# A change to a kernel

A Trainium2 kernel in raw Bass. Each change is traced through the code before it is run; then its result is given, and at the end why.

## The inputs

The reference program's inputs, by name, type and shape:

~~~text
x: float32 [16, 128, 256]
ctx_1024: float32 [16, 128, 128]
fside_BxSx2_0: float32 [16, 128, 2]
L0_xattn_Wq: float32 [256, 256]
L0_xattn_Wkv: float32 [128, 512]
L0_xattn_Wout: float32 [256, 256]
L0_xattn_bout: float32 [256]
L0_ffn_gate_w: float32 [32, 256]
L0_ffn_w_gate_up: float32 [32, 256, 352]
L0_ffn_w_down: float32 [32, 176, 256]
L0_ffn_ws_gate_up: float32 [256, 704]
L0_ffn_ws_down: float32 [352, 256]
~~~

## The kernel

This version passes the check below. Parts that the changes do not touch are left out, as marked.

~~~python
from contextlib import ExitStack
import numpy as np
import concourse.bass as bass
from concourse import mybir
ALU = mybir.AluOpType
ACT = mybir.ActivationFunctionType
AX = mybir.AxisListType
F32 = mybir.dt.float32
F16 = mybir.dt.float16
U32 = mybir.dt.uint32
P = 128
NB, D, DC = 16, 256, 128
NH, HD = 32, 8
QUADS, SLOT = NH // 4, 32
DK = D // P
MAXROW = 3 * HD
SCALE = float(1.0 / np.sqrt(np.float32(HD)))
EPS = 1e-5
TWO_PI = 6.283185
BIG = 12582912.0
NE, INNER, TOPK, CAP = 32, 176, 6, 48
GROUPS, TOPG = 8, 3
SHARED = 2 * INNER
ROUTE_SCALE = 16.0
WUP = 64.0
RESIDENT = 10
IH = INNER // 2
T = NB * P
NPAIR, LANE = NE // 2, 64
COUNT_ACT = 4
class Batch:
    def __init__(self, half, par):
        self.half, self.par = half + par // 2, par % 2
        self.n = 2 * self.half + self.par
    def __add__(self, k):
        return Batch(self.half, self.par + k) if k >= 0 or self.par + k >= 0 else Batch(self.half - 1, self.par + k + 2)
def at_least(eng, sem, count):
    if not isinstance(count, int) or count > 0:
        eng.wait_ge(sem, count)
def build(nc, x, ctx_in, pos, wq, wkv, wout, bout, gate_w, w_gu, w_dn, ws_gu, ws_dn, out):
    with ExitStack() as es:
        def keep(name, shape, dt=F32):
            return es.enter_context(nc.sbuf_tensor(name, shape, dt))
        def sem(name):
            return es.enter_context(nc.semaphore(name))
        X = keep("X", [P, NB, D])
        identf = keep("identf", [P, P])
        st2 = keep("st2", [P, NB, 6])
        ring = Ring(nc, keep, sem, w_gu, w_dn)
# ... lines 50 to 53 left out
    def __init__(self, nc, keep, sem, w_gu, w_dn):
        gu = keep("ring_gu", [P, RESIDENT, 2, DK, 2 * INNER])
        dn = keep("ring_dn", [IH, RESIDENT, 2, 2, D])
        self.gu, self.dn = ([t[:, n] for n in range(RESIDENT)] for t in (gu, dn))
        self.pair_in = [sem(f"pair_in{n}") for n in range(RESIDENT)]
        self.sem = sem
        self.w_gu = w_gu.rearrange("e (c p) f -> p e c f", p=P)
        self.w_dn = w_dn.rearrange("e (p m) n -> p e m n", m=2)
    def more(self, memory):
        gu, dn = 2 * DK * 2 * INNER, 2 * 2 * D
        self.gu.append(memory[:, 0:gu].rearrange("p (e c f) -> p e c f", e=2, c=DK))
        self.dn.append(memory[0:IH, gu:gu + dn].rearrange("p (e m n) -> p e m n", e=2, m=2))
        self.pair_in.append(self.sem(f"pair_in{len(self.pair_in)}"))
    def load(self, eng, pair):
        place = pair % len(self.gu)
        for e in range(2):
            eng.dma_start(self.gu[place][:, e], self.w_gu[:, 2 * pair + e]).then_inc(self.pair_in[place], 16)
        eng.dma_start(self.dn[place], self.w_dn[:, 2 * pair:2 * pair + 2]).then_inc(self.pair_in[place], 16)
    def wait(self, eng, pair):
        eng.wait_ge(self.pair_in[pair % len(self.gu)], 48 * (1 + pair // len(self.gu)))
class Ahead:
    def __init__(self, nc, keep, sem, gate_w, ws_gu, ws_dn):
        self.gw = keep("gw", [NE, D])
        self.WSG = keep("WSG", [P, DK, 2, 2 * SHARED], F16)
        self.WSD = keep("WSD", [P, 3, D])
        self.zero = keep("zero", [P, D])
        self.gw_in, self.wsg_in, self.w2_in, self.zero_ok = sem("gw_in"), sem("wsg_in"), sem("w2_in"), sem("zero_ok")
        self.wsg_hi, self.wsg_lo = sem("wsg_hi"), sem("wsg_lo")
        self.sources = gate_w, ws_gu, ws_dn
    def load(self, eng, part, raw):
        gate_w, ws_gu, ws_dn = self.sources
        if part < DK:
            eng.dma_start(raw[:, part, :], ws_gu[part * P:part * P + P]).then_inc(self.wsg_in, 16)
        if part == DK:
            eng.dma_start(self.WSD[:, 0:2, :], ws_dn[0:2 * P].rearrange("(c p) n -> p c n", p=P)).then_inc(self.w2_in, 16)
        if part == DK + 1:
            eng.dma_start(self.WSD[0:SHARED - 2 * P, 2, :], ws_dn[2 * P:SHARED]).then_inc(self.w2_in, 16)
            eng.dma_start(self.gw[:, :], gate_w).then_inc(self.gw_in, 16)
    def split_hi(self, act, raw):
        act.wait_ge(self.wsg_in, 16 * DK)
        act.activation(self.WSG[:, :, 0, :], raw[:, :, :], ACT.Copy, scale=WUP).then_inc(self.wsg_hi, 1)
    def split_lo(self, dve, raw):
        dve.wait_ge(self.wsg_hi, 1)
        dve.scalar_tensor_tensor(out=self.WSG[:, :, 1, :], in0=raw[:, :, :], scalar=WUP, in1=self.WSG[:, :, 0, :],
                                 op0=ALU.mult, op1=ALU.subtract).then_inc(self.wsg_lo, 1)
    PARTS = DK + 2
def attention(nc, sem, X, identf, st2, ring, ahead, x, ctx_in, pos, wq, wkv, wout, bout):
    with ExitStack() as es:
        def sb(name, shape, dt=F32):
            return es.enter_context(nc.sbuf_tensor(name, shape, dt))
        POS = sb("POS", [P, NB, 2])
        WQ = sb("WQ", [P, DK, D])
        WKV = sb("WKV", [P, 2 * D])
        WO = sb("WO", [P, DK, D])
        BO = sb("BO", [P, D])
        identh = sb("identh", [P, P], F16)
        CT = [sb(f"CT{i}", [P, DC]) for i in range(2)]
        xn = sb("xn", [P, D])
        xcT = [sb(f"xcT{i}", [P, 3, P]) for i in range(2)]
        t1 = sb("t1", [P, 2 * D])
        t2 = sb("t2", [P, 2 * D])
        rot = sb("rot", [P, 2 * D])
        tokst = [sb(f"tokst{i}", [P, 2, NH, SLOT], F16) for i in range(2)]
        qst = [sb(f"qst{i}", [P, QUADS, P], F16) for i in range(2)]
        kT = sb("kT", [P, QUADS, P], F16)
        kz = [sb(f"kz{i}", [P, 4, QUADS, P], F16) for i in range(2)]
        V = [sb(f"V{i}", [P, NH, SLOT]) for i in range(2)]
        mx = [sb(f"mx{i}", [P, P], F16) for i in range(2)]
        mxs = [sb(f"mxs{i}", [8, P], F16) for i in range(2)]
        pw = [sb(f"pw{i}", [P, 4 * P]) for i in range(4)]
        OT = [sb(f"OT{i}", [P, 4, P]) for i in range(2)]
        rec = sb("rec", [P, 2, NH // 2])
        attn = sb("attn", [P, D])
        attnT = sb("attnT", [P, DK, P])
        st1 = sb("st1", [P, NB, 6])
        mv1 = sb("mv1", [P, NB, 2])
        rs1 = sb("rs1", [P, NB, 1])
        nb1 = sb("nb1", [P, NB, 1])
        ang = sb("ang", [P, 2, NB, 2, 2])
        turns = sb("turns", [P, 2, NB, 2, 2])
        raw_wsg = sb("raw_wsg", [P, DK, 2 * SHARED])
        RC = sb("RC", [P, NB, 4, 2])
        RS = sb("RS", [P, NB, 4, 2])
        bank = [es.enter_context(nc.psum_tensor(f"bank{i}", [P, 512], F32)) for i in range(8)]
        SB, STB, OB, M0, M1 = bank[0:2], bank[2:4], bank[4:6], bank[6], bank[7]
        x_in = [sem(f"x_in{i}") for i in range(4)]
        pos_in, w_in, bo_in = sem("pos_in"), sem("w_in"), sem("bo_in")
        ctx_in_s = [sem(f"ctx_in{i}") for i in range(2)]
        consts, consts2, kz_zero = sem("consts"), sem("consts2"), sem("kz_zero")
        mx_zero = sem("mx_zero")
        stat1, mv1_ok, std1, rs1_ok = sem("stat1"), sem("mv1_ok"), sem("std1"), sem("rs1_ok")
# ... lines 145 to 150 left out
        kz_in = [sem(f"kz_in{i}") for i in range(2)]
        v_mm, v_ok = sem("v_mm"), sem("v_ok")
        s_mm, max_ok, mxT_mm, mxs_ok = sem("s_mm"), sem("max_ok"), sem("mxT_mm"), sem("mxs_ok")
        mr_in = [sem(f"mr_in{i}") for i in range(2)]
        st_mm, exp_ok, pv_mm, OT_ok = sem("st_mm"), sem("exp_ok"), sem("pv_mm"), sem("OT_ok")
        ob_mm, rec_ok, attn_ok = sem("ob_mm"), sem("rec_ok"), sem("attn_ok")
        attnT_mm, attnT_ok, wo_mm, x1_ok, st2_ok = (sem(n) for n in ("attnT_mm", "attnT_ok", "wo_mm", "x1_ok", "st2_ok"))
        xr = x.rearrange("b p d -> p b d")
        def periods(eng, period):
            for n in range(-3, 2):
                period(Batch(n // 2, n % 2))
            with eng.Fori(0, 5) as i:
                for u in range(2):
                    period(Batch(i, 2 + u))
            for n in range(12, NB + 1):
                period(Batch(n // 2, n % 2))
        def inside(b, lo=0, hi=NB - 1):
            return not isinstance(b.n, int) or lo <= b.n <= hi
        def split(eng, m):
# ... lines 170 to 174 left out
            for w in (1, 0):
# ... lines 176 to 184 left out
                a = (1 + w) * HD
                eng.tensor_copy(tokst[m.par][:, w, :, a:a + HD], hi).then_inc(tokst_ok, 1)
        block = es.enter_context(nc.Block())
        @block.sync
        def _(sp):
            sp.dma_start(POS[:, :, :], pos.rearrange("b p a -> p b a")).then_inc(pos_in, 16)
            for c in range(4):
                sp.dma_start(X[:, 4 * c:4 * c + 4, :], xr[:, 4 * c:4 * c + 4, :]).then_inc(x_in[c], 16)
                if c == 0:
                    sp.dma_start(CT[0][:, :], ctx_in[0]).then_inc(ctx_in_s[0], 16)
                    sp.dma_start(WQ[:, :, :], wq.rearrange("(c p) n -> p c n", p=P)).then_inc(w_in, 16)
                    sp.dma_start(WKV[:, :], wkv).then_inc(w_in, 16)
                    sp.dma_start(WO[:, :, :], wout.rearrange("(c p) n -> p c n", p=P)).then_inc(w_in, 16)
                    sp.dma_start(BO[:, :], bout.rearrange("(a n) -> a n", a=1).broadcast_to([P, D])).then_inc(bo_in, 16)
            def period(b):
                m1, m4 = b + 1, b + 4
                if inside(m1):
                    if isinstance(b.n, int) and b.n < 1:
                        sp.wait_ge(kz_zero, 2)
                        sp.wait_ge(kT_ok, m1.n + 1)
                    else:
                        sp.wait_ge(exp_ok, QUADS * b.n)
                    for j in range(4):
                        sp.dma_start(kz[m1.par][32 * j:32 * j + 32, j, :, :],
                                     kT[32 * j:32 * j + 32, :, :]).then_inc(kz_in[m1.par], 16)
                for g in (1, 3, 5, 7):
                    who, half = (b, (g + 3) // 2) if g < 5 else (m1, (g - 5) // 2)
                    if inside(who):
                        k = 4 * who.n + half
                        sp.wait_ge(mxs_ok, k + 1)
                        sp.dma_start(qst[who.par][MAXROW:P:SLOT, 2 * half:2 * half + 2, :],
                                     mxs[half % 2][:, :]).then_inc(mr_in[half % 2], 16)
                    if g == 1 and inside(m4):
                        at_least(sp, xcT_mm, m4.n - 1)
                        sp.wait_ge(consts, 2)
                        sp.dma_start(CT[m4.par][:, :], ctx_in[m4.n]).then_inc(ctx_in_s[m4.par], 16)
            periods(sp, period)
        @block.gpsimd
        def _(pool):
            pool.memset(identf[:, :], 0.0).then_inc(consts, 1)
            pool.memset(identh[:, :], 0.0).then_inc(consts, 1)
            pool.wait_ge(consts, 2)
            for m in (identf, identh):
                pool.affine_select(out=m[:, :], in_=m[:, :], compare_op=ALU.not_equal, fill=1.0, base=0,
                                   pattern=[[-1, P]], channel_multiplier=1).then_inc(consts2, 1)
            for i in range(2):
                pool.memset(tokst[i][:, :, :, MAXROW:SLOT], 0.0).then_inc(consts2, 1)
            pool.wait_ge(consts2, 4)
            for i in range(2):
                pool.memset(tokst[i][:, 1, :, MAXROW:MAXROW + 1], 1.0).then_inc(consts2, 1)
            for i in range(2):
                pool.memset(V[i][:, :, HD + 1:SLOT], 0.0).then_inc(consts, 1)
                pool.memset(V[i][:, :, HD:HD + 1], 1.0).then_inc(consts, 1)
            pool.memset(ahead.zero[:, :], 0.0).then_inc(ahead.zero_ok, 1)
            for i in range(2):
                pool.memset(kz[i][:, :, :, :], 0.0).then_inc(kz_zero, 1)
            def add_bias(m):
                at_least(pool, xn_ok, m.n + 1)
                pool.tensor_tensor(X[:, m.n, :], X[:, m.n, :], BO[:, :], ALU.add).then_inc(x_biased, 1)
            pool.wait_ge(bo_in, 16)
            def period(b):
                if inside(b + 3):
                    add_bias(b + 3)
                    if not (isinstance(b.n, int) and b.n == -3):
                        split(pool, b + 3)
            periods(pool, period)
        @block.scalar
        def _(act):
            act.wait_ge(turn_s, 5)
            act.activation(ang[:, :, :, :, :], turns[:, :, :, :, :], ACT.Sin, scale=TWO_PI).then_inc(sin_s, 1)
            def std(a, e, k):
                act.wait_ge(mv1_ok, 2 * k + 2)
                act.activation(rs1[:, a:e, 0], nb1[:, a:e, 0], ACT.Sqrt).then_inc(std1, 1)
            std(0, 4, 0)
            def norm(m):
                act.wait_ge(rs1_ok, 2 if isinstance(m.n, int) and m.n < 4 else 4)
                at_least(act, xcT_mm, m.n)
                act.activation(xn[:, :], X[:, m.n, :], ACT.Identity, bias=nb1[:, m.n, :],
                               scale=rs1[:, m.n, :]).then_inc(xn_ok, 1)
            def evac_xcT(m):
                at_least(act, xcT_mm, m.n + 1)
                at_least(act, v_mm, m.n - 1)
                act.copy(xcT[m.par][:, :, :], M1[:, 0:3 * P].rearrange("p (c t) -> p c t", c=3)).then_inc(xcT_ok, 1)
            norm(Batch(0, 0))
            def period(b):
                m1, m2, m3, m4, o = b + 1, b + 2, b + 3, b + 4, b + -1
                for g in range(QUADS):
                    if inside(b):
                        act.wait_ge(st_mm, QUADS * b.n + g + 1)
                        at_least(act, pv_mm, QUADS * b.n + g - 3)
                        act.activation(pw[g % 4][:, :], STB[g % 2][:, :], ACT.Exp, scale=SCALE).then_inc(exp_ok, 1)
                    if g == 0 and inside(m1):
                        at_least(act, v_mm, m1.n + 1)
                        at_least(act, pv_mm, QUADS * b.n)
                        act.copy(V[m1.par][:, :, 0:HD], M0[:, 0:D].rearrange("p (h d) -> p h d", d=HD)).then_inc(v_ok, 1)
                    if g == 0 and inside(m3):
                        evac_xcT(m3)
                    if g == 1 and inside(m1):
                            at_least(act, qstT_mm, m1.n + 1)
                            at_least(act, st_mm, QUADS * b.n)
                            act.copy(qst[m1.par][:, :, :], M0[:, :].bitcast(F16).rearrange("p (q t) -> p q t", q=QUADS)).then_inc(qst_ok, 1)
                    if g == 2 and inside(o):
                        evac_OT(o, 1)
                    if g == 4 and inside(m4):
                        norm(m4)
                    if g == 4 and isinstance(b.n, int) and b.n == -1:
                        std(4, NB, 1)
                    if g in (3, 6) and isinstance(b.n, int) and b.n < 2:
                        ring.load(act, 2 * (b.n + 3) + g // 6)
                    if g in (3, 6) and isinstance(b.n, int) and 12 <= b.n < 12 + ahead.PARTS // 2:
                        ahead.load(act, 2 * (b.n - 12) + g // 6, raw_wsg)
                    if g == 7 and isinstance(b.n, int) and b.n == 14:
                        ahead.split_hi(act, raw_wsg)
                    if g == 5 and inside(b):
                        evac_OT(b, 0)
                    if g == 5 and inside(o):
                        act.wait_ge(attnT_mm, o.n + 1)
                        at_least(act, wo_mm, o.n)
                        act.copy(attnT[:, :, :], M0[:, D:2 * D].rearrange("p (c t) -> p c t", c=DK)).then_inc(attnT_ok, 1)
                    if g == 6 and inside(m2):
                        at_least(act, kstT_mm, m2.n + 1)
                        if inside(m1):
                            act.wait_ge(kz_in[m1.par], 64 * (m1.half + 1))
                        act.copy(kT[:, :, :], M1[:, :].bitcast(F16).rearrange("p (q t) -> p q t", q=QUADS)).then_inc(kT_ok, 1)
            def evac_OT(m, half):
                act.wait_ge(pv_mm, QUADS * m.n + 4 * half + 4)
                at_least(act, ob_mm, 2 * m.n + half - 1)
                act.copy(OT[half][:, :, :], OB[half][:, :].rearrange("p (q t) -> p q t", q=4)).then_inc(OT_ok, 1)
            periods(act, period)
        @block.vector
        def _(dve):
            freq = [float(np.float32(10000.0) ** np.float32(-f / 2)) for f in range(2)]
            dve.wait_ge(pos_in, 16)
            for f in range(2):
                for c in range(2):
                    dve.tensor_scalar(turns[:, c, :, :, f], POS[:, :, :], freq[f] / (2 * np.pi), 0.25 * c,
                                      ALU.mult, ALU.add).then_inc(turn_s, 1)
            for i in range(2):
                dve.memset(mx[i][:, :], 0.0).then_inc(mx_zero, 1)
            dve.wait_ge(turn_s, 4)
            dve.tensor_scalar(ang[:, :, :, :, :], turns[:, :, :, :, :], BIG, BIG, ALU.add, ALU.subtract).then_inc(rope_tab, 1)
            dve.wait_ge(rope_tab, 1)
            dve.tensor_tensor(turns[:, :, :, :, :], turns[:, :, :, :, :], ang[:, :, :, :, :], ALU.subtract).then_inc(turn_s, 1)
            def statistics(a, e, k):
# ... lines 329 to 338 left out
                if k == 0:
# ... lines 340 to 342 left out
                    for r in range(2):
                        dve.tensor_copy(RC[:, :, :, r], cos)
                        dve.tensor_scalar(RS[:, :, :, r], sin, -1.0 if r == 0 else 1.0, None, ALU.mult).then_inc(rope_tab, 1)
                dve.wait_ge(std1, k + 1)
                dve.reciprocal(rs1[:, a:e, 0], rs1[:, a:e, 0]).then_inc(rs1_ok, 1)
                dve.wait_ge(rs1_ok, 2 * k + 1)
                dve.scalar_tensor_tensor(out=nb1[:, a:e, 0], in0=mv1[:, a:e, 0], scalar=-1.0, in1=rs1[:, a:e, 0],
                                         op0=ALU.mult, op1=ALU.mult).then_inc(rs1_ok, 1)
            statistics(0, 4, 0)
            dve.wait_ge(mx_zero, 2)
            dve.wait_ge(rope_tab, 3)
            def rope_cos(m):
                at_least(dve, qk_mm, m.n + 1)
                at_least(dve, rot_ok[0], m.n)
                o1 = t1[:, :].rearrange("p (x a) -> p x a", a=8)
                rc = RC[:, m.n].rearrange("p a r -> p (a r)").unsqueeze(1).broadcast_to([P, 2 * NH, 8])
                dve.tensor_tensor(o1, M1[:, :].rearrange("p (x a) -> p x a", a=8), rc, ALU.mult)
            def rope_sin(m):
                qk = M1[:, :].rearrange("p (x a r) -> p x a r", a=4, r=2)
                o2 = t2[:, :].rearrange("p (x a r) -> p x a r", a=4, r=2)
                for r in range(2):
                    rs = RS[:, m.n, :, r].unsqueeze(1).broadcast_to([P, 2 * NH, 4])
                    ins = dve.tensor_tensor(o2[:, :, :, r], qk[:, :, :, 1 - r], rs, ALU.mult)
                ins.then_inc(rope_ok, 1)
            def row_max(m, u):
                dve.wait_ge(s_mm, QUADS * m.n + u + 1)
                if not (isinstance(m.n, int) and 4 * m.n + u // 2 < 2):
                    dve.wait_ge(mxT_mm, 4 * m.n + u // 2 - 1)
                dve.tensor_reduce(mx[u // 2 % 2][:, u % 2:8:2], SB[u % 2][:, :].rearrange("p (j t) -> p j t", j=4),
                                  axis=AX.X, op=ALU.max, negate=True).then_inc(max_ok, 1)
            def evac_max(m, half):
                k = 4 * m.n + half
                dve.wait_ge(mxT_mm, k + 1)
                at_least(dve, mr_in[half % 2], 16 * (2 * m.n + half // 2))
                dve.tensor_copy(mxs[half % 2][:, :], SB[1][0:8, 0:P // 2].bitcast(F16)).then_inc(mxs_ok, 1)
            def normalise(m, half):
                at_least(dve, ob_mm, 2 * m.n + half + 1)
                ob = OB[half][:, :].rearrange("p (h s) -> p h s", s=SLOT)
                at_least(dve, attn_ok, 2 * m.n + half)
                dve.reciprocal(rec[:, half, :], ob[:, :, HD]).then_inc(rec_ok, 1)
                at_least(dve, attnT_mm, m.n)
                dve.wait_ge(rec_ok, 2 * m.n + half + 1)
                dve.tensor_tensor(attn[:, half * P:half * P + P].rearrange("p (h d) -> p h d", d=HD), ob[:, :, 0:HD],
                                  rec[:, half, :].unsqueeze(2).broadcast_to([P, NH // 2, HD]), ALU.mult).then_inc(attn_ok, 1)
            def period(b):
                m1, m3, o = b + 1, b + 3, b + -1
                for g in range(QUADS):
                    if g == 7 and inside(o):
                        dve.wait_ge(wo_mm, o.n + 1)
                        dve.wait_ge(x_biased, o.n + 1)
                        dve.tensor_tensor(X[:, o.n, :], M0[:, 0:D], X[:, o.n, :], ALU.add).then_inc(x1_ok, 1)
                    if g == 3 and inside(m3):
                        rope_cos(m3)
                    if g % 2 == 1:
                        who, half = (b, (g + 3) // 2) if g < 5 else (m1, (g - 5) // 2)
                        if inside(who):
                            evac_max(who, half)
                    who, u = (b, g + 5) if g < 3 else (m1, g - 3)
                    if inside(who):
                        row_max(who, u)
                    if g == 7 and inside(o):
                        dve.wait_ge(x1_ok, o.n + 1)
                        dve.wait_ge(rope_tab, 3)
                        dve.bn_stats(st2[:, o.n, :], X[:, o.n, :]).then_inc(st2_ok, 1)
                    if g == 0 and inside(o):
                        normalise(o, 0)
                    if g == 3 and inside(o):
                        normalise(o, 1)
                    if g == 4 and inside(m3):
                        rope_sin(m3)
                    if g == 4 and isinstance(b.n, int) and b.n == -3:
                        split(dve, m3)
                    if g == 4 and isinstance(b.n, int) and b.n == -2:
                        statistics(4, NB, 1)
                    if g == 7 and isinstance(b.n, int) and b.n == 15:
                        ahead.split_lo(dve, raw_wsg)
            periods(dve, period)
        @block.tensor
        def _(pe):
            pe.wait_ge(consts2, 2)
            def transpose_xc(m):
                at_least(pe, xn_ok, m.n + 1)
                pe.wait_ge(ctx_in_s[m.par], 16 * (m.half + 1))
                at_least(pe, rope_ok, m.n)
                at_least(pe, kT_ok, m.n - 1)
                for c in range(DK):
                    pe.transpose(M1[:, c * P:c * P + P], xn[:, c * P:c * P + P], identf[:, :])
                pe.transpose(M1[:, DK * P:DK * P + P], CT[m.par][:, :], identf[:, :]).then_inc(xcT_mm, 1)
            def project_k(m):
                at_least(pe, xcT_ok, m.n + 1)
                pe.matmul(M1[:, D:2 * D], xcT[m.par][:, DK, :], WKV[:, 0:D], start=True, stop=True)
            def project_q(m):
                for c in range(DK):
                    ins = pe.matmul(M1[:, 0:D], xcT[m.par][:, c, :], WQ[:, c, :], start=(c == 0), stop=(c == DK - 1))
                ins.then_inc(qk_mm, 1)
            def transpose_q(m):
                at_least(pe, tokst_ok, 2 * m.n + 2)
                at_least(pe, v_ok, m.n + 1)
                for q in range(QUADS):
                    ins = pe.transpose(M0[:, q * 64:q * 64 + 64].bitcast(F16), tokst[m.par][:, 0, 4 * q:4 * q + 4, :], identh[:, :])
                ins.then_inc(qstT_mm, 1)
            def transpose_k(m):
                at_least(pe, tokst_ok, 2 * m.n + 1)
                at_least(pe, rope_ok, min(m.n + 2, NB) if isinstance(m.n, int) else m.n + 2)
                for q in range(QUADS):
                    ins = pe.transpose(M1[:, q * 64:q * 64 + 64].bitcast(F16), tokst[m.par][:, 1, 4 * q:4 * q + 4, :], identh[:, :])
                ins.then_inc(kstT_mm, 1)
            def project_v(m):
                at_least(pe, x1_ok, m.n - 2)
                pe.matmul(M0[:, 0:D], xcT[m.par][:, DK, :], WKV[:, D:2 * D], start=True, stop=True).then_inc(v_mm, 1)
            def logits_q(m, u):
                if u == 0:
                    at_least(pe, qst_ok, m.n + 1)
                    pe.wait_ge(kz_in[m.par], 64 * (m.half + 1))
                at_least(pe, max_ok, QUADS * m.n + u - 1)
                if u % 2:
                    at_least(pe, mxs_ok, 4 * m.n + u // 2)
                pe.matmul(SB[u % 2][:, :], qst[m.par][:, u, :], kz[m.par][:, :, u, :], start=True, stop=True).then_inc(s_mm, 1)
            def transpose_max(m, half):
                pe.wait_ge(max_ok, QUADS * m.n + 2 * half + 2)
                pe.transpose(SB[1][:, 0:P // 2].bitcast(F16), mx[half % 2][:, :], identh[:, :]).then_inc(mxT_mm, 1)
            def logits_k(m, g):
                at_least(pe, exp_ok, QUADS * m.n + g - 1)
                if g % 2 == 0:
                    half = g // 2
                    pe.wait_ge(mr_in[half % 2], 16 * (2 * m.n + half // 2 + 1))
                for j in range(4):
                    ins = pe.matmul(STB[g % 2][:, j * P:j * P + P], kz[m.par][:, j, g, :], qst[m.par][:, g, :],
                                    start=True, stop=True)
                ins.then_inc(st_mm, 1)
            def weigh_values(m, g):
                pe.wait_ge(exp_ok, QUADS * m.n + g + 1)
                if isinstance(m.n, int) and m.n == 0 and g == 0:
                    pe.wait_ge(consts, 6)
                if g == 0:
                    at_least(pe, v_ok, m.n + 1)
                if g % 4 == 0:
                    at_least(pe, attn_ok, 2 * m.n + g // 4 - 1)
                for j in range(4):
                    ins = pe.matmul(OB[g // 4][32 * j:32 * j + 32, (g % 4) * P:(g % 4) * P + P], V[m.par][:, 4 * g + j, :],
                                    pw[g % 4][:, j * P:j * P + P], start=True, stop=True, tile_position=(0, 32 * j))
                ins.then_inc(pv_mm, 1)
            def transpose_outputs(m, half):
                pe.wait_ge(OT_ok, 2 * m.n + half + 1)
                for q in range(4):
                    ins = pe.transpose(OB[half][:, q * P:q * P + P], OT[half][:, q, :], identf[:, :])
                ins.then_inc(ob_mm, 1)
            def transpose_attn(m):
                pe.wait_ge(attn_ok, 2 * m.n + 2)
                pe.wait_ge(qst_ok, min(m.n + 3, NB) if isinstance(m.n, int) else m.n + 3)
                for c in range(DK):
                    ins = pe.transpose(M0[:, D + c * P:D + c * P + P], attn[:, c * P:c * P + P], identf[:, :])
                ins.then_inc(attnT_mm, 1)
            def project_out(m):
                pe.wait_ge(attnT_ok, m.n + 1)
                for c in range(DK):
                    ins = pe.matmul(M0[:, 0:D], attnT[:, c, :], WO[:, c, :], start=(c == 0), stop=(c == DK - 1))
                ins.then_inc(wo_mm, 1)
            pe.wait_ge(w_in, 48)
            def period(b):
                m1, m2, m3, o = b + 1, b + 2, b + 3, b + -1
                for g in range(QUADS):
                    if inside(b):
                        logits_k(b, g)
                    if g % 2 == 1:
                        who, half = (b, (g + 3) // 2) if g < 5 else (m1, (g - 5) // 2)
                        if inside(who):
                            transpose_max(who, half)
                    who, u = (b, g + 5) if g < 3 else (m1, g - 3)
                    if inside(who):
                        logits_q(who, u)
                    if g == 0 and inside(m1):
                        project_v(m1)
                    who, q = (b, g - 2) if g else (o, QUADS - 2)
                    if g % 2 == 0 and inside(who):
                        weigh_values(who, q)
                        weigh_values(who, q + 1)
                    if g == 0 and inside(m3):
                        transpose_xc(m3)
                    if g == 1 and inside(m1):
                        transpose_q(m1)
                    if g == 1 and inside(m3):
                        project_k(m3)
                    if g == 2 and inside(m3):
                        project_q(m3)
                    if g == 3 and inside(o):
                        transpose_outputs(o, 1)
                    if g == 4 and inside(o):
                        transpose_attn(o)
                    if g == 5 and inside(m2):
                        transpose_k(m2)
                    if g == 6 and inside(o):
                        project_out(o)
                    if g == 7 and inside(b):
                        transpose_outputs(b, 0)
            periods(pe, period)
def mixture(nc, sem, X, identf, st2, ring, ahead, out):
    G4, R = 4, CAP // 4
    FC = [(0, 128), (128, 128), (256, SHARED - 256)]
    SPLIT = [(c, a, b) for c in range(DK) for a, b in ((0, 0), (0, 1), (1, 0))]
    COUNTED = [r for n in range(R - COUNT_ACT) for r in (n, n + R - COUNT_ACT) if n < COUNT_ACT or r == n]
    AHEAD = 3
    HB = 6
    H_STORED = [16 * len(range(i, NB // 2, HB // 2)) for i in range(HB // 2)]
    ROW = D + NE
    with ExitStack() as es:
        def sb(name, shape, dt=F32):
            return es.enter_context(nc.sbuf_tensor(name, shape, dt))
        table = nc.dram_tensor("table", (T, ROW), F32, kind="Internal").ap()
        gw, WSG, WSD, zero, gw_in, w2_in = ahead.gw, ahead.WSG, ahead.WSD, ahead.zero, ahead.gw_in, ahead.w2_in
        odd = nc.dram_tensor("odd", (T + CAP, D), F32, kind="Internal").ap()
# ... lines 554 to 600 left out
        bank = [es.enter_context(nc.psum_tensor(f"mbank{i}", [P, 512], F32)) for i in range(8)]
        GU, TB, LG = bank[0:4], bank[5:7], bank[7]
        DN = bank[4], bank[7]
        XB = bank[5], bank[0], bank[6], bank[1]
        EB, YB, ET = bank[0:3], bank[3:5], bank[5:7]
# ... lines 606 to 622 left out
        def product(c):
            return (ac_ok, c + 1) if c < 9 else (ac3_ok, c - 8)
        def tiles(k, half=None):
            a = 4 * k + (2 * half if half else 0)
            return range(a, a + (4 if half is None else 2))
        def place_rows(eng, copy, r):
            eng.wait_ge(xb_mm, r + 1)
            for c in range(DK):
                ins = copy(xbT[:, c, 0:NE * CAP].rearrange("p (e g r) -> p r g e", e=NE, g=G4)[:, r],
                           XB[r % 4][:, c * P:c * P + P].rearrange("p (g e) -> p g e", g=G4))
            ins.then_inc(xb_ok[r % 2], 1)
# ... lines 634 to 637 left out
        def _(sp):
            for j in range(NB // 2):
                sp.wait_ge(h_ok, 2 * j + 2)
                i = j % (HB // 2)
                sp.dma_start(table[2 * j * P:2 * j * P + 2 * P, 0:D].rearrange("(b p) d -> p b d", p=P),
                             h[:, 2 * i:2 * i + 2, :]).then_inc(h_in[i], 16)
            sp.wait_ge(ahead.zero_ok, 1)
            sp.dma_start(out[T:T + CAP, :], zero[0:CAP, :]).then_inc(zero_in, 16)
            sp.dma_start(odd[T:T + CAP, :], zero[0:CAP, :]).then_inc(zero_in, 16)
            sp.dma_start(odd[0:T, :].rearrange("(b p) d -> p b d", p=P), zero[:, :].unsqueeze(1).broadcast_to([P, NB, D])).then_inc(zero_in, 16)
            sp.wait_ge(wt_ok, 1)
            sp.dma_start(table[:, D:ROW].rearrange("(b p) e -> p b e", p=P), wt[:, :, :]).then_inc(wt_in, 16)
            for k in range(4):
                if k == 3:
                    sp.wait_ge(up_mm, 12)
                    ring.load(sp, RESIDENT)
                sp.wait_ge(ro_ok, 4 * k + 4)
                sp.dma_start(out[512 * k:512 * k + 512, :].rearrange("(b p) d -> p b d", p=P), X[:, 4 * k:4 * k + 4, :]).then_inc(ro_in, 16)
            sp.wait_ge(ro_in, 16 * 4)
            ring.load(sp, RESIDENT + 1)
            for k in range(RESIDENT + 2, NPAIR):
                sp.wait_ge(y_mm, k - RESIDENT - 1)
                ring.load(sp, k)
        @block.gpsimd
        def _(pool):
# ... lines 663 to 665 left out
            pool.affine_select(out=tri[:, 0:P], in_=tri[:, 0:P], compare_op=ALU.is_ge, fill=0.0, base=0,
                               pattern=[[1, P]], channel_multiplier=-1).then_inc(mc2_ok, 1)
            pool.iota(io8[:, :], [[1, GROUPS]], base=0, channel_multiplier=0, allow_small_or_imprecise_dtypes=True).then_inc(mc2_ok, 1)
            pool.iota(io32[:, :], [[1, NE]], base=0, channel_multiplier=0, allow_small_or_imprecise_dtypes=True).then_inc(mc2_ok, 1)
            pool.iota(io64[:, :], [[0, 2], [1, LANE]], base=0, channel_multiplier=0, allow_small_or_imprecise_dtypes=True).then_inc(mc2_ok, 1)
            pool.memset(xbT[:, :, NE * CAP:], 0.0).then_inc(mc2_ok, 1)
            pool.iota(pcol[:, :], [[0, 1]], base=0, channel_multiplier=1, allow_small_or_imprecise_dtypes=True).then_inc(mc2_ok, 1)
            for g in range(G4):
                rows = slice(NE * g, NE * g + NE)
                pool.wait_ge(mc2_ok, 7 + 2 * g)
                pool.iota(thr[rows, :], [[1, R]], base=R * g, channel_multiplier=0, allow_small_or_imprecise_dtypes=True).then_inc(mc2_ok, 1)
                pool.iota(own[rows, :], [[1, NE]], base=0, channel_multiplier=-1, allow_small_or_imprecise_dtypes=True).then_inc(mc2_ok, 1)
            def gated(k, f):
                n = FC[f][1]
                pool.wait_ge(sg_ok, 3 * k + f + 1)
                pool.tensor_tensor(ac[k % 2][0:n, f, :], ac[k % 2][0:n, f, :], sg[(3 * k + f) % 2][0:n, :], ALU.mult).then_inc(ac_ok, 1)
            def residual(k, half=None):
                for m in tiles(k, half):
                    pool.wait_ge(dn_ok, m + 1)
                    pool.tensor_tensor(X[:, m, :], X[:, m, :], ro[m % 2][:, :], ALU.add).then_inc(ro_ok, 1)
            def gather(i):
                for n in range(3 * i, 3 * i + 3):
                    pool.wait_ge(toki_ok, n + 1)
                    r = COUNTED[n]
                    pool.indirect_dma_start(xg[:, r, :], None, table[:, :], bass.IndirectOffsetOnAxis(ap=toki[:, r:r + 1], axis=0)
                                            ).then_inc(xg_in[r], 16)
# ... lines 692 to 725 left out
        def _(act):
# ... lines 727 to 731 left out
            def norm(m):
                at_least(act, hT_mm, m - HB + 1)
                at_least(act, h_in[m % HB // 2], 16 * (m // HB))
                act.activation(h[:, m % HB, :], X[:, m, :], ACT.Identity, bias=nb2[:, m:m + 1],
                               scale=rs2[:, m:m + 1]).then_inc(h_ok, 1)
            def hi(m):
                act.wait_ge(hT_mm, m + 1)
                act.copy(hT[:, 0, :, m * P:m * P + P], TB[m % 2][:, 0:D].rearrange("p (c t) -> p c t", c=DK)).then_inc(hT_hi, 1)
            for m in range(NB + AHEAD):
                if m < NB:
# ... lines 742 to 755 left out
            def shared_rows(k, half=None):
                for m in tiles(k, half):
                    act.wait_ge(dn_mm, m + 1)
                    at_least(act, ro_ok, m - 1)
                    act.copy(ro[m % 2][:, :], DN[m % 2][:, 0:D]).then_inc(dn_ok, 1)
            def count(n):
                r = R - COUNT_ACT + n
                if n == 0:
                    act.wait_ge(cum_ok, 4)
                    act.wait_ge(cnt_ok, 1)
                else:
                    act.wait_ge(cnt_act, n)
                act.activation(junk2, cum[:, :], ACT.Sign, bias=thr_half[:, r:r + 1], scale=-1.0,
                               accum_out=tok[:, r:r + 1]).then_inc(cnt_act, 1)
# ... lines 770 to 796 left out
            def evac_eaT(k):
                act.wait_ge(eaT_mm, k + 1)
                at_least(act, y_mm, k - 1)
                act.copy(eaT[k % 2][:, :, :], ET[k % 2][0:IH, 0:2 * P].rearrange("p (m q) -> p m q", m=2)).then_inc(eaT_ok, 1)
            for k in range(NPAIR):
                act.wait_ge(eup_mm, k + 1)
# ... lines 803 to 810 left out
        def _(dve):
            done = [0]
            def step(ins):
                done[0] += 1
                ins.then_inc(route, 1)
                dve.wait_ge(route, done[0])
# ... lines 817 to 821 left out
            dve.wait_ge(std2, 1)
            dve.reciprocal(rs2[:, :], rs2[:, :]).then_inc(rs2_ok, 1)
            dve.wait_ge(rs2_ok, 1)
            dve.scalar_tensor_tensor(out=nb2[:, :], in0=mv2[:, :, 0], scalar=-1.0, in1=rs2[:, :],
                                     op0=ALU.mult, op1=ALU.mult).then_inc(rs2_ok, 1)
            dve.wait_ge(gwT_hi, 1)
            dve.scalar_tensor_tensor(out=gwT[:, 1], in0=TB[0][:, 0:DK * NE].rearrange("p (c e) -> p c e", c=DK), scalar=WUP,
                                     in1=gwT[:, 0], op0=ALU.mult, op1=ALU.subtract).then_inc(gwT_ok, 1)
            def evac_logits(k):
                dve.wait_ge(lgT_mm, k + 1)
                at_least(dve, lg_mm, k - 1)
                dve.tensor_scalar(sg[k % 2][0:NE, :], DN[0][0:NE, :], 1 / WUP, None, ALU.mult).then_inc(lgT_ok, 1)
            for m in range(NB):
                rows, part = TB[m % 2][:, 0:D].rearrange("p (c t) -> p c t", c=DK), slice(m * P, m * P + P)
# ... lines 836 to 859 left out
            step(dve.tensor_reduce(smx[:, :], sc[:, :, :], axis=AX.X, op=ALU.max))
            dve.tensor_tensor(sc[:, :, :], sc[:, :, :], smx[:, :].unsqueeze(2).broadcast_to([P, NB, NE]), ALU.subtract).then_inc(sc_ok, 1)
            dve.wait_ge(ex_ok, 1)
            step(dve.tensor_reduce(ssum[:, :], ex[:, :, :], axis=AX.X, op=ALU.add))
            step(dve.reciprocal(smx[:, :], ssum[:, :]))
            dve.scalar_tensor_tensor(out=wt[:, :, :], in0=ex[:, :, :], scalar=ROUTE_SCALE,
                                     in1=smx[:, :].unsqueeze(2).broadcast_to([P, NB, NE]), op0=ALU.mult, op1=ALU.mult).then_inc(wt_ok, 1)
            for m in range(NB):
                ins = dve.max(gv[:, m, :], ex[:, m, :])
# ... lines 869 to 873 left out
            def mask(k):
                to = chosen if k == 0 else eq[k % 3]
                done[0] += 1
                dve.tensor_tensor(to[:, :, :], io32[:, :].unsqueeze(1).broadcast_to([P, NB, NE]),
                                  eih[:, :, k].unsqueeze(2).broadcast_to([P, NB, NE]), ALU.is_equal).then_inc(route, 1)
            mask(0)
            mask(1)
# ... lines 881 to 909 left out
            for f in range(3):
                n = FC[f][1]
                dve.wait_ge(sg_ok, 9 + f + 1)
                dve.tensor_tensor(ac[1][0:n, f, :], ac[1][0:n, f, :], sg[(9 + f) % 2][0:n, :], ALU.mult).then_inc(ac3_ok, 1)
            own_r = own[:, :].unsqueeze(1).broadcast_to([P, R, NE])
            dve.tensor_tensor(tw[:, :, 0, :], own_r, tok[:, :].unsqueeze(2).broadcast_to([P, R, NE]), ALU.mult)
            for r in range(1, R, 2):
                place_rows(dve, dve.tensor_copy, r)
            for r in range(R):
                dve.wait_ge(xg_in[r], 16)
            dve.tensor_tensor(tw[:, :, 1, :], own_r, xg[:, :, D:ROW], ALU.mult).then_inc(tw_ok, 1)
            def places():
                dve.wait_ge(tw_mm, 1)
                step(dve.tensor_copy(twp[:, :, :], LG[:, 0:2 * NE].rearrange("p (a e) -> p a e", a=2)))
                step(dve.tensor_scalar(inv[:, :], twp[0:CAP, 0, :], float(T), pcol[:, :], ALU.is_ge, ALU.mult))
                dve.tensor_tensor(dst[:, :], inv[:, :], twp[0:CAP, 0, :], ALU.add)
                for w in range(2):
                    rows = slice(LANE * w, LANE * w + LANE)
                    step(dve.tensor_copy(wpair[rows, :], twp[rows, 1, w:NE:2]))
            def weighted(k):
                dve.wait_ge(y_mm, k + 1)
                for w in range(2):
                    at_least(dve, add_in[w], 16 * (k - 2))
                dve.tensor_scalar(ys[k % 3][:, :], YB[k % 2][:, 0:D], wpair[:, k:k + 1], None, ALU.mult).then_inc(ys_ok, 1)
            for k in range(NPAIR):
                dve.wait_ge(es_ok, k + 1)
                at_least(dve, eaT_mm, k - 1)
                dve.tensor_tensor(ea[k % 2][:, :, :], EB[k % 3][:, INNER:2 * INNER].rearrange("p (q m) -> p m q", m=2),
                                  es_[k % 2][:, :, :], ALU.mult).then_inc(ea_ok, 1)
                if k == 0:
                    places()
# ... lines 941 to 952 left out
            def logits(k):
                pe.wait_ge(hT_ok, 4 * k + 4)
                at_least(pe, lgT_ok, k)
                for i, (c, a, b) in enumerate(SPLIT):
                    ins = pe.matmul(DN[0][0:NE, :], gwT[:, a, c, :], hT[:, b, c, 512 * k:512 * k + 512],
                                    start=(i == 0), stop=(i == len(SPLIT) - 1))
                ins.then_inc(lgT_mm, 1)
            def turn_logits(k):
                pe.wait_ge(lgT_ok, k + 1)
                for m in range(4 * k, 4 * k + 4):
                    ins = pe.transpose(LG[:, m * NE:m * NE + NE], sg[k % 2][0:NE, (m - 4 * k) * P:(m - 4 * k) * P + P], identf[0:NE, 0:NE])
                ins.then_inc(lg_mm, 1)
# ... lines 965 to 978 left out
            def up(k, f):
                i, (a, n) = 3 * k + f, FC[f]
                at_least(pe, sg_ok, i - 1)
                for w in range(2):
                    for j, (c, u, v) in enumerate(SPLIT):
                        ins = pe.matmul(GU[2 * (i % 2) + w][0:n, :], WSG[:, c, u, w * SHARED + a:w * SHARED + a + n],
                                        hT[:, v, c, 512 * k:512 * k + 512], start=(j == 0), stop=(j == len(SPLIT) - 1))
                ins.then_inc(up_mm, 1)
# ... lines 987 to 996 left out
            def cumulate(c):
                at_least(pe, cum_ok, c - 1)
                for i in range(4):
                    ins = pe.matmul(TB[c % 2][:, i * P:512], chosen4[:, 4 * c + i, :, :], tri[:, 0:512 - i * P], start=(i == 0), stop=(i == 3))
                ins.then_inc(cum_mm, 1)
# ... lines 1002 to 1030 left out
            def tokens_weights():
                pe.wait_ge(tw_ok, 1)
                pe.wait_ge(dn_ok, NB)
                for r in range(R):
                    ins = pe.matmul(LG[:, 0:2 * NE], place[:, r, :], tw[:, r, :, :], start=(r == 0), stop=(r == R - 1))
                ins.then_inc(tw_mm, 1)
# ... lines 1037 to 1047 left out
            def pair_turn(k):
                pe.wait_ge(ea_ok, k + 1)
                at_least(pe, eaT_ok, k - 1)
                for m in range(2):
                    ins = pe.transpose(ET[k % 2][0:IH, m * P:m * P + P], ea[k % 2][:, m, :], identf[:, :])
                ins.then_inc(eaT_mm, 1)
# ... lines 1054 to 1077 left out
_INS = ["x", "ctx_1024", "fside_BxSx2_0", "L0_xattn_Wq", "L0_xattn_Wkv", "L0_xattn_Wout", "L0_xattn_bout",
        "L0_ffn_gate_w", "L0_ffn_w_gate_up", "L0_ffn_w_down", "L0_ffn_ws_gate_up", "L0_ffn_ws_down"]
def kernel(**inputs):
# ... lines 1081 to 1084 left out
    for name in _INS:
        a = np.ascontiguousarray(inputs[name])
        arrays[f"in_{name}"] = a
        args.append(nc.dram_tensor(f"in_{name}", a.shape, F32, kind="ExternalInput").ap())
    out = nc.dram_tensor("out", (T + CAP, D), F32, kind="ExternalOutput").ap()
# ... lines 1090 to 1093 left out
~~~

## The check

Each version is built for the chip and then run in the instruction-level simulator with its race detector on. The run must end, and the outputs must be finite and agree with the reference within bounds. A version can fail by a data race, a semaphore race, a deadlock, NaN or inf, wrong values, a read of memory that it has not written, or a refusal by the build. The simulator fills memory that was never written with NaN and refuses most reads of bytes that still belong to an earlier tile. The race detector takes semaphore waits and drains, with what follows from them, as order. Queue order serves between TensorE's matmuls and transposes, except in the row-tile case below; on another engine it does not order a compute instruction's write after an earlier compute instruction's read, whatever the distance. It also counts as data races, when nothing orders them, two engines on one PSUM bank and 32-partition quadrant, reads included; two matmuls from different row tiles of one tiling mode into one bank and quadrant; and two Pool instructions in which different Q7 cores both read or both write the same 16 partitions, the cores being counted from each operand's start partition. A wait on an engine's compute instruction covers its earlier compute instructions. Most reads of SBUF or PSUM bytes last written under another tensor's name are refused, padding included.

## Change 1, to the kernel above

~~~diff
--- before.py
+++ after.py
@@ -14,6 +14,7 @@
 QUADS, SLOT = NH // 4, 32
 DK = D // P
 MAXROW = 3 * HD
+HALF = SLOT // 2
 SCALE = float(1.0 / np.sqrt(np.float32(HD)))
 EPS = 1e-5
 TWO_PI = 6.283185
@@ -117,12 +118,13 @@
         qst = [sb(f"qst{i}", [P, QUADS, P], F16) for i in range(2)]
         kT = sb("kT", [P, QUADS, P], F16)
         kz = [sb(f"kz{i}", [P, 4, QUADS, P], F16) for i in range(2)]
-        V = [sb(f"V{i}", [P, NH, SLOT]) for i in range(2)]
+        V = [sb(f"V{i}", [P, NH * SLOT + HALF]) for i in range(2)]
+        Vh = [v[:, :].rearrange("p (f x) -> p f x", f=2)[:, :, 0:NH // 2 * SLOT].rearrange("p f (h s) -> p f h s", s=SLOT) for v in V]
         mx = [sb(f"mx{i}", [P, P], F16) for i in range(2)]
         mxs = [sb(f"mxs{i}", [8, P], F16) for i in range(2)]
         pw = [sb(f"pw{i}", [P, 4 * P]) for i in range(4)]
-        OT = [sb(f"OT{i}", [P, 4, P]) for i in range(2)]
-        rec = sb("rec", [P, 2, NH // 2])
+        OT = sb("OT", [P, 4, P])
+        rec = sb("rec", [P, NH // 2, 2])
         attn = sb("attn", [P, D])
         attnT = sb("attnT", [P, DK, P])
         st1 = sb("st1", [P, NB, 6])
@@ -233,8 +235,10 @@
             for i in range(2):
                 pool.memset(tokst[i][:, 1, :, MAXROW:MAXROW + 1], 1.0).then_inc(consts2, 1)
             for i in range(2):
-                pool.memset(V[i][:, :, HD + 1:SLOT], 0.0).then_inc(consts, 1)
-                pool.memset(V[i][:, :, HD:HD + 1], 1.0).then_inc(consts, 1)
+                pool.memset(V[i][:, :], 0.0).then_inc(consts, 1)
+            pool.wait_ge(consts, 4)
+            for i in range(2):
+                pool.memset(Vh[i][:, :, :, HD], 1.0).then_inc(consts, 1)
             pool.memset(ahead.zero[:, :], 0.0).then_inc(ahead.zero_ok, 1)
             for i in range(2):
                 pool.memset(kz[i][:, :, :, :], 0.0).then_inc(kz_zero, 1)
@@ -275,8 +279,9 @@
                         act.activation(pw[g % 4][:, :], STB[g % 2][:, :], ACT.Exp, scale=SCALE).then_inc(exp_ok, 1)
                     if g == 0 and inside(m1):
                         at_least(act, v_mm, m1.n + 1)
+                        act.wait_ge(consts, 6)
                         at_least(act, pv_mm, QUADS * b.n)
-                        act.copy(V[m1.par][:, :, 0:HD], M0[:, 0:D].rearrange("p (h d) -> p h d", d=HD)).then_inc(v_ok, 1)
+                        act.copy(Vh[m1.par][:, :, :, 0:HD], M0[:, 0:D].rearrange("p (f h d) -> p f h d", f=2, d=HD)).then_inc(v_ok, 1)
                     if g == 0 and inside(m3):
                         evac_xcT(m3)
                     if g == 1 and inside(m1):
@@ -284,7 +289,7 @@
                             at_least(act, st_mm, QUADS * b.n)
                             act.copy(qst[m1.par][:, :, :], M0[:, :].bitcast(F16).rearrange("p (q t) -> p q t", q=QUADS)).then_inc(qst_ok, 1)
                     if g == 2 and inside(o):
-                        evac_OT(o, 1)
+                        evac_OT(o)
                     if g == 4 and inside(m4):
                         norm(m4)
                     if g == 4 and isinstance(b.n, int) and b.n == -1:
@@ -295,8 +300,6 @@
                         ahead.load(act, 2 * (b.n - 12) + g // 6, raw_wsg)
                     if g == 7 and isinstance(b.n, int) and b.n == 14:
                         ahead.split_hi(act, raw_wsg)
-                    if g == 5 and inside(b):
-                        evac_OT(b, 0)
                     if g == 5 and inside(o):
                         act.wait_ge(attnT_mm, o.n + 1)
                         at_least(act, wo_mm, o.n)
@@ -306,10 +309,10 @@
                         if inside(m1):
                             act.wait_ge(kz_in[m1.par], 64 * (m1.half + 1))
                         act.copy(kT[:, :, :], M1[:, :].bitcast(F16).rearrange("p (q t) -> p q t", q=QUADS)).then_inc(kT_ok, 1)
-            def evac_OT(m, half):
-                act.wait_ge(pv_mm, QUADS * m.n + 4 * half + 4)
-                at_least(act, ob_mm, 2 * m.n + half - 1)
-                act.copy(OT[half][:, :, :], OB[half][:, :].rearrange("p (q t) -> p q t", q=4)).then_inc(OT_ok, 1)
+            def evac_OT(m):
+                act.wait_ge(pv_mm, QUADS * m.n + QUADS)
+                at_least(act, ob_mm, m.n)
+                act.copy(OT[:, :, :], OB[m.par][:, :].rearrange("p (q t) -> p q t", q=4)).then_inc(OT_ok, 1)
             periods(act, period)
         @block.vector
         def _(dve):
@@ -375,15 +378,15 @@
                 dve.wait_ge(mxT_mm, k + 1)
                 at_least(dve, mr_in[half % 2], 16 * (2 * m.n + half // 2))
                 dve.tensor_copy(mxs[half % 2][:, :], SB[1][0:8, 0:P // 2].bitcast(F16)).then_inc(mxs_ok, 1)
-            def normalise(m, half):
-                at_least(dve, ob_mm, 2 * m.n + half + 1)
-                ob = OB[half][:, :].rearrange("p (h s) -> p h s", s=SLOT)
-                at_least(dve, attn_ok, 2 * m.n + half)
-                dve.reciprocal(rec[:, half, :], ob[:, :, HD]).then_inc(rec_ok, 1)
+            def normalise(m):
+                at_least(dve, ob_mm, m.n + 1)
+                ob = OB[m.par][:, :].rearrange("p (x f s) -> p x f s", f=2, s=HALF)
+                at_least(dve, attn_ok, m.n)
+                dve.reciprocal(rec[:, :, :], ob[:, :, :, HD]).then_inc(rec_ok, 1)
                 at_least(dve, attnT_mm, m.n)
-                dve.wait_ge(rec_ok, 2 * m.n + half + 1)
-                dve.tensor_tensor(attn[:, half * P:half * P + P].rearrange("p (h d) -> p h d", d=HD), ob[:, :, 0:HD],
-                                  rec[:, half, :].unsqueeze(2).broadcast_to([P, NH // 2, HD]), ALU.mult).then_inc(attn_ok, 1)
+                dve.wait_ge(rec_ok, m.n + 1)
+                dve.tensor_tensor(attn[:, :].rearrange("p (f x d) -> p x f d", f=2, d=HD), ob[:, :, :, 0:HD],
+                                  rec[:, :, :].unsqueeze(3).broadcast_to([P, NH // 2, 2, HD]), ALU.mult).then_inc(attn_ok, 1)
             def period(b):
                 m1, m3, o = b + 1, b + 3, b + -1
                 for g in range(QUADS):
@@ -404,10 +407,8 @@
                         dve.wait_ge(x1_ok, o.n + 1)
                         dve.wait_ge(rope_tab, 3)
                         dve.bn_stats(st2[:, o.n, :], X[:, o.n, :]).then_inc(st2_ok, 1)
-                    if g == 0 and inside(o):
-                        normalise(o, 0)
                     if g == 3 and inside(o):
-                        normalise(o, 1)
+                        normalise(o)
                     if g == 4 and inside(m3):
                         rope_sin(m3)
                     if g == 4 and isinstance(b.n, int) and b.n == -3:
@@ -472,23 +473,22 @@
                 ins.then_inc(st_mm, 1)
             def weigh_values(m, g):
                 pe.wait_ge(exp_ok, QUADS * m.n + g + 1)
-                if isinstance(m.n, int) and m.n == 0 and g == 0:
-                    pe.wait_ge(consts, 6)
                 if g == 0:
                     at_least(pe, v_ok, m.n + 1)
-                if g % 4 == 0:
-                    at_least(pe, attn_ok, 2 * m.n + g // 4 - 1)
+                    at_least(pe, attn_ok, m.n - 1)
                 for j in range(4):
-                    ins = pe.matmul(OB[g // 4][32 * j:32 * j + 32, (g % 4) * P:(g % 4) * P + P], V[m.par][:, 4 * g + j, :],
-                                    pw[g % 4][:, j * P:j * P + P], start=True, stop=True, tile_position=(0, 32 * j))
+                    a = (4 * g + j) * SLOT
+                    ins = pe.matmul(OB[m.par][32 * j:32 * j + 32, (g % 4) * P:(g % 4) * P + P], V[m.par][:, a:a + SLOT],
+                                    pw[g % 4][:, j * P:j * P + P], start=(g == 0), stop=(g >= 4), tile_position=(0, 32 * j),
+                                    skip_group_check=True)
                 ins.then_inc(pv_mm, 1)
-            def transpose_outputs(m, half):
-                pe.wait_ge(OT_ok, 2 * m.n + half + 1)
+            def transpose_outputs(m):
+                pe.wait_ge(OT_ok, m.n + 1)
                 for q in range(4):
-                    ins = pe.transpose(OB[half][:, q * P:q * P + P], OT[half][:, q, :], identf[:, :])
+                    ins = pe.transpose(OB[m.par][:, q * P:q * P + P], OT[:, q, :], identf[:, :])
                 ins.then_inc(ob_mm, 1)
             def transpose_attn(m):
-                pe.wait_ge(attn_ok, 2 * m.n + 2)
+                pe.wait_ge(attn_ok, m.n + 1)
                 pe.wait_ge(qst_ok, min(m.n + 3, NB) if isinstance(m.n, int) else m.n + 3)
                 for c in range(DK):
                     ins = pe.transpose(M0[:, D + c * P:D + c * P + P], attn[:, c * P:c * P + P], identf[:, :])
@@ -513,10 +513,12 @@
                         logits_q(who, u)
                     if g == 0 and inside(m1):
                         project_v(m1)
-                    who, q = (b, g - 2) if g else (o, QUADS - 2)
-                    if g % 2 == 0 and inside(who):
-                        weigh_values(who, q)
-                        weigh_values(who, q + 1)
+                    if g == 0 and inside(o):
+                        for q in range(4, QUADS):
+                            weigh_values(o, q)
+                    if g == 4 and inside(b):
+                        for q in range(4):
+                            weigh_values(b, q)
                     if g == 0 and inside(m3):
                         transpose_xc(m3)
                     if g == 1 and inside(m1):
@@ -526,15 +528,13 @@
                     if g == 2 and inside(m3):
                         project_q(m3)
                     if g == 3 and inside(o):
-                        transpose_outputs(o, 1)
+                        transpose_outputs(o)
                     if g == 4 and inside(o):
                         transpose_attn(o)
                     if g == 5 and inside(m2):
                         transpose_k(m2)
                     if g == 6 and inside(o):
                         project_out(o)
-                    if g == 7 and inside(b):
-                        transpose_outputs(b, 0)
             periods(pe, period)
 def mixture(nc, sem, X, identf, st2, ring, ahead, out):
     G4, R = 4, CAP // 4
~~~

### Trace

1. The diff, hunk by hunk.
- Constants: `HALF = SLOT // 2` = 16.
- Buffers: `V[i]` becomes `[P, NH * SLOT + HALF]` with a view `Vh`; `OT` becomes one buffer; `rec` becomes `[P, 16, 2]`.
- Pool: a whole-`V` memset, `wait_ge(consts, 4)`, then ones through `Vh`.
- ACT: the V copy goes through `Vh` and adds `wait_ge(consts, 6)`; `evac_OT` runs once per batch at g 2 on `OB[m.par]`.
- DVE: one `normalise` per batch at g 3; `attn_ok`, `rec_ok` and `ob_mm` count batches.
- PE: `weigh_values` accumulates heads h and h+16 into one bank per batch; calls move to g 4 (q 0..3) and to g 0 of the next period (q 4..7); `transpose_outputs` runs once.

2. Semaphore `consts`. The two identity memsets give 2, the two V memsets give 4, and the two ones memsets give 6. ACT's first copy waits for 6, so it follows both the zero and the ones writes. PE's removed `pe.wait_ge(consts, 6)` is covered by `at_least(pe, v_ok, m.n + 1)`, since v_ok comes after ACT's wait. The second Pool memset overlaps the first, and `pool.wait_ge(consts, 4)` orders them. This closes.

3. PSUM group. For batch m, g = 0 has `start=True`, once per j, each in its own 32-partition quadrant of `OB[m.par]`. The Trainium skill's PSUM page says `first_mm` clears the bits of the whole 2 KiB bank on the written quadrants. So g = 1, 2, 3 (columns 128, 256, 384) find clear bits and overwrite, and g = 4..7 find set bits and add. Does anything touch that bank between g 4 of period m and g 0 of period m+1? `transpose_outputs(o)` at g 3 comes before the start of batch b and uses the opposite parity. Nothing intervenes. All column tiles use row 0 with K = 128, so no second row tile exists.

4. Bank reuse. `weigh_values(m, 0)` waits for `attn_ok >= m - 1`, which is normalise of batch m-2, the last reader of `OB[m.par]`. For m = 2 the wait is 1, met in period 1 at DVE g 3. Evacuation waits for `pv_mm >= 8m + 8`, the transposes wait for `OT_ok >= m + 1`, and normalise waits for `ob_mm >= m + 1`. The single `OT` is rewritten after `ob_mm >= m`, the previous batch's transposes. `rec` is rewritten after `attn_ok >= m`, `attn` after `attnT_mm >= m`. All ordered.

5. Deadlock over `pw` (4 buffers). Exp g of batch b waits for `pv_mm >= 8b + g - 3`.
- Exp 4 needs 8b+1, from PE g 4. There PE issues `logits_k(b, 4)`, which waits for `exp_ok >= 8b + 3`, and then weighs 0..3, needing exp 0..3.
- Exp 7 needs 8b+4, also from PE g 4.
- Exp 0 of the next period needs weigh of q 4, issued at PE g 0, where `exp_ok` up to 8(b+1) comes from the finished ACT period.
- ACT's V copy for b+1 at g 0 needs `pv_mm >= 8b`, issued by PE at g 0 before `transpose_q` asks for v_ok.
- PE g 3 waits for OT_ok, given by ACT g 2 after exp 2 (`st_mm` 8b+3, issued at PE g 2).
- DVE's g 3 `row_max(m1, 0)` needs s_mm from `logits_q(m1, 0)`, which PE issues before the transposes.
- `project_v(m1)` waits for `x1_ok >= b - 1`, from DVE g 7 of the previous period.

No cycle shows.

6. Layout of `Vh`. `V[i]` holds 32 * 32 + 16 = 1040 elements per partition. `rearrange("p (f x) -> p f x", f=2)` gives x = 520. The slice `0:NH // 2 * SLOT` is 0:512, 16 slots of 32. Thus f = 0 starts at 0 and f = 1 starts at 520. The highest element is 520 + 511 = 1031, in bounds.

How far is the second half displaced within its slots? PE reads `V[m.par][:, a:a + SLOT]` with a = (4g + j) * 32. For head 16, a = 512. The values are written at 520..527, slot columns 8..15, and the one at 520 + 8 = 528, slot column 16. The displacement is 520 - 512 = 8, not 16: dividing the buffer in two spreads the HALF elements over both halves.

7. What normalise expects. The bank after transposing has column q*128 + 32j + s. `"p (x f s) -> p x f s", f=2, s=HALF` takes s columns 0..15 for f = 0 and 16..31 for f = 1. The denominators are read at `ob[:, :, :, HD]`, slot columns 8 and 24.
- Slot column 24: in a first-half slot, only columns 0..7 (values) and 8 (one) are nonzero. In a second-half slot, only 8..15 and 16 are. So column 24 of every stationary slot keeps the memset's 0.0. Is another slot's data reaching it? Head 17 begins at 552, which is column 8 of slot 544; no.
- Slot column 8 holds the first-half denominator plus the second-half value 0, which is already wrong.

8. Run for m = 0, x = 0. The OB row 24 is 0 * pw summed for g = 0, plus 0 * pw for g = 4, with finite exps: exactly 0. After `evac_OT` and the transpose, column 24 is 0. `dve.reciprocal(rec[:, :, :], ob[:, :, :, HD])` gives 1/0 = inf for f = 1 on all 128 tokens and all 16 x. The product uses slot columns 16..23: column 16 is the second-half denominator, positive, so inf; columns 17..23 are 0, so 0 * inf = NaN. Heads 16..31 of `attn`, columns 128..255, are nonfinite. `transpose_attn` and `project_out` carry NaN into X and on to the output. This is certain on every schedule.

9. Remaining places. Operands are at most 4-D: the copy out `[P, 2, 16, 8]`, the tensor_tensor `[P, 16, 2, 8]`. One PSUM tensor enters each DVE instruction. Space: V adds 128 bytes in total and OT loses 2048, so it shrinks. All of V is memset, so no unwritten byte is read. The unprinted `split` and `statistics` do not bear on this finding.

10. Weighing. Ordering, banks and counts close. The layout fault is certain: the pad of HALF cut by f = 2 shifts by 8, while the readers assume 16. It also garbles finite values in column 8, but the reciprocal of an exact zero yields inf and then NaN at the first normalise. The forecast is a failure by NaN or inf.

Verdict before the run: it produces NaN or inf (chance of passing: 3 in 100).

### Result

The version produced NaN or inf.

~~~text
NonfiniteError: rec has 16384 nonfinite elements, 50%
~~~

## Trying a fix

Steps 6 to 8 found this. The message's 16384 is half of 32768 = 128 * 16 * 2 * 8, `rec` as broadcast into `normalise`'s product: the f = 1 half, reciprocals of zero. Splitting `V` by two needs a pad of `2 * HALF`, so that f = 1 starts at 528.

~~~diff
--- before.py
+++ after.py
@@ -119,5 +119,5 @@
         kT = sb("kT", [P, QUADS, P], F16)
         kz = [sb(f"kz{i}", [P, 4, QUADS, P], F16) for i in range(2)]
-        V = [sb(f"V{i}", [P, NH * SLOT + HALF]) for i in range(2)]
+        V = [sb(f"V{i}", [P, NH * SLOT + 2 * HALF]) for i in range(2)]
         Vh = [v[:, :].rearrange("p (f x) -> p f x", f=2)[:, :, 0:NH // 2 * SLOT].rearrange("p f (h s) -> p f h s", s=SLOT) for v in V]
         mx = [sb(f"mx{i}", [P, P], F16) for i in range(2)]
~~~

With 1056 elements, f = 1 starts at 528, so head 16's values fill slot columns 16..23 and its one fills 24, where `normalise` reads. The highest index is 1039 and the whole buffer is zeroed. The two buffers grow by 128 bytes together, well under what `OT` freed. The remaining risk is a race or accumulation fault in the regrouped weighing that the NaN hid; the counts and bank reuse close when traced again. Chance of passing: 90 in 100.

The patched version passed the check.

The pass confirms that `2 * HALF` cures the fault: the second half now sits where `normalise` reads. The races and accumulation faults that the forecast feared did not show in the check; the patched version was not run on a chip. Nothing of the change is given up: one bank per batch, one `OT` and one `normalise` remain, at the price of 64 bytes a partition in each `V`. No other printed place needs the mend.

## Why change 1 failed

The deciding rule is arithmetic in the code: cutting a buffer in two also cuts its pad in two, so the pad has to be twice the shift that the readers assume. Before the change no shift existed. Every head's values and one sat in columns 0..8 of its own slot, and `normalise` read column `HD` of each slot. A chip would be harmed too: the zeros come from the kernel's own writes, and heads 16 to 31 would have no usable denominator. What a chip's reciprocal returns for zero was not run.

The trace in hindsight. The forecast of NaN or inf was right. Step 6 decided it by computing the half length 520 and the shift 8, and steps 7 and 8 carried it to a zero in column 24 and its reciprocal.

Step 8's later NaN in `attn` was not observed, since the check stopped at `rec`, an input of the product that writes `attn`.

The patched version alters only the size of `V` and keeps the semaphores and accumulation of steps 2 to 5. It passed, so the check found no fault there.

To carry over. When a padded buffer is cut into two equal parts to shift one part, divide the pad by two: the second of two parts moves by half the pad. Check that shift against the column at which every reader looks.
